# A change to a kernel

A Trainium2 kernel in raw Bass. Each change is traced through the code before it is run; then its result is given, and at the end why.

## The inputs

From the reference program:

~~~python
kernel_name = 'mk_flamingo_gated_d2_seqx_r8_a1b2dc'
~~~

The reference program's inputs, by name, type and shape:

~~~text
x: float32 [16, 128, 256]
ctx_2048: float32 [16, 128, 256]
mask_BxSxS2_ff0: float32 [16, 128, 128]
g_xattn: float32 [2]
g_ffn: float32 [2]
L0_xattn_theta_w: float32 [64, 128]
L0_xattn_theta_b: float32 [64]
L0_xattn_phi_w: float32 [64, 128]
L0_xattn_phi_b: float32 [64]
L0_xattn_g_w: float32 [64, 128]
L0_xattn_g_b: float32 [64]
L0_xattn_ln_gamma: float32 [64, 256]
L0_xattn_ln_beta: float32 [64, 256]
L0_xattn_out_w: float32 [128, 64]
L0_xattn_out_b: float32 [128]
L0_ffn_Wr: float32 [16, 256]
L0_ffn_bias: float32 [16]
L0_ffn_Wg: float32 [16, 256, 128]
L0_ffn_Wu: float32 [16, 256, 128]
L0_ffn_Wd: float32 [16, 128, 256]
L0_ffn_sWg: float32 [256, 128]
L0_ffn_sWu: float32 [256, 128]
L0_ffn_sWd: float32 [128, 256]
L1_xattn_Wq: float32 [256, 256]
L1_xattn_bq: float32 [256]
L1_xattn_Wk: float32 [256, 256]
L1_xattn_bk: float32 [256]
L1_xattn_Wv: float32 [256, 256]
L1_xattn_bv: float32 [256]
L1_ffn_gate_w: float32 [16, 256]
L1_ffn_expert_gate_up: float32 [16, 352, 256]
L1_ffn_expert_down: float32 [16, 256, 176]
L1_ffn_shared_gate_up: float32 [1408, 256]
L1_ffn_shared_down: float32 [256, 704]
L1_ffn_shared_gate_vec: float32 [1, 256]
~~~

## The kernel

This version passes the check below. Parts that the changes do not touch are left out, as marked.

~~~python
from contextlib import ExitStack
import concourse.bass as bass
from concourse import mybir
F32 = mybir.dt.float32
F32R = mybir.dt.float32r
ALU = mybir.AluOpType
ACT = mybir.ActivationFunctionType
AX_X = mybir.AxisListType.X
P = 128
NB, D = 16, 256
DC = D // P
LAT = 64
BLK = 512
NBLK = NB * P // BLK
PER = BLK // P
NE = 16
NCW = NE + 1
NL = NCW + 1
NSENT = 8
GRAIN = 16
WGU, WD = 2 * DC * P, D
WT = WGU + WD
TILES = (17, 28)
TOPK = (2, 4)
TOPK_EPS = 1e-9
LN_EPS = 1e-5
EXPERT = (P, 176)
SLOTS = 4
def gated_blocks(nc, x_in, ctx_in, mask_in, gates_in, ident_in,
                 lat_w, lat_b, lat_out_w, lat_out_b, lat_norm,
                 qkv_w, qk_b, v_b, router_w, router_b, ffn_w, out):
    with ExitStack() as ctx:
        def sb(name, shape, dt=F32):
            return ctx.enter_context(nc.sbuf_tensor(name, shape, dt))
        def sem(name):
            return ctx.enter_context(nc.semaphore(name))
        x = sb("x", [P, NB, D])
        xn_comb = sb("xn_comb", [P, NB * D])
        xn = xn_comb[:, :].rearrange("p (b d) -> p b d", b=NB)
        comb = xn_comb[:, :].rearrange("p (b j n) -> p b j n", b=NBLK, j=2)
        xT_hi = sb("xT_hi", [P, DC, NB * P], F32R)
        xT_lo = sb("xT_lo", [P, DC, NB * P], F32R)
        ctx_accT = sb("ctx_accT", [P, NB * D])
        ctx_sb = ctx_accT[:, :].rearrange("p (b d) -> p b d", b=NB)
        accT = ctx_accT[:, :].rearrange("p (c n) -> p c n", c=DC)
        mask = sb("mask", [P, NB, P])
        ident = sb("ident", [P, P])
        tg = sb("tg", [P, 4])
        mhalf = sb("mhalf", [P, NB])
        ones = sb("ones", [LAT, LAT])
        bn6 = sb("bn6", [P, NB, 6])
        mv = sb("mv", [P, NB, 2])
        ve = sb("ve", [P, NB])
        rstd = sb("rstd", [P, NB])
        lw = sb("lw", [P, 3, LAT])
        lb = sb("lb", [LAT, 3])
        low = sb("low", [LAT, P])
        lob = sb("lob", [P, 1])
        lnorm = sb("lnorm", [LAT, 2, D])
        shared_bufs = sb("shared_bufs", [P, 6656])
        at = [0]
        def part(n, rows=P):
            a = at[0]
            at[0] += n
            return shared_bufs[0:rows, a:a + n]
        thph = [part(2 * D, LAT).rearrange("p (a t) -> p a t", a=2) for _ in range(2)]
        g_sb = [part(2 * LAT) for _ in range(4)]
        txT = [part(2 * LAT) for _ in range(2)]
        p_sb = [part(2 * D).rearrange("p (c s) -> p c s", c=2) for _ in range(2)]
        pT_sb = [part(2 * D) for _ in range(2)]
        tx = [part(D, LAT) for _ in range(4)]
        hu = [part(D, LAT) for _ in range(2)]
        hv = [part(D, LAT) for _ in range(2)]
        hr = [part(D, LAT) for _ in range(2)]
        assert at[0] <= 6656
        at[0] = 0
        QT = [part(DC * BLK).rearrange("p (c n) -> p c n", c=DC) for _ in range(2)]
        KT = [part(DC * BLK).rearrange("p (c n) -> p c n", c=DC) for _ in range(2)]
        V_sb = [part(D) for _ in range(4)]
        sm = [part(P) for _ in range(2)]
        pr = [part(P) for _ in range(2)]
        prT = [part(P) for _ in range(2)]
        assert at[0] <= 6656
        nmx = sb("nmx", [P, 2, 2])
        rs = sb("rs", [P, 4, 2])
        rr = sb("rr", [P, 2, 2])
        tx6 = sb("tx6", [LAT, 2, 6])
        txmv = sb("txmv", [LAT, 2, 2])
        mu = sb("mu", [LAT, 4, 1])
        dmu = sb("dmu", [LAT, 2, 1])
        q2 = sb("q2", [LAT, 2, 1])
        hve = sb("hve", [LAT, 2, 1])
        hrstd = sb("hrstd", [LAT, 2, 1])
        qkv_raw = sb("qkv_raw", [P, 3 * DC * D])
        qkv_hi = sb("qkv_hi", [P, 3 * DC * D], F32R)
        qkv_lo = sb("qkv_lo", [P, 3 * DC * D], F32R)
        qkb = sb("qkb", [P, 2, DC])
        vb = sb("vb", [P, D])
        nmx1 = sb("nmx1", [P, 2, 1])
        rs1 = sb("rs1", [P, 4, 1])
        rr1 = sb("rr1", [P, 2, 1])
        rt1 = sb("rt1", [P, 2, 1])
        rw_raw = sb("rw_raw", [P, 2, DC * NL])
        rw = sb("rw", [P, 2 * DC, 2, NL], F32R)
        rb = sb("rb", [P, NE])
        z = sb("z", [P, PER, NCW])
        ez = sb("ez", [P, PER, NE])
        es = sb("es", [P, PER])
        rowst = sb("rowst", [P, PER])
        rowrc = sb("rowrc", [P, PER])
        probs = sb("probs", [P, PER, NE + NSENT])
        rest = sb("rest", [P, PER, NE + NSENT])
        top8 = sb("top8", [P, PER, 8])
        cw = sb("cw", [P, PER, NCW])
        cwT = sb("cwT", [NCW, 2, BLK])
        cw_rows = [nc.dram_tensor("cw_rows0", (NCW, NB * P), F32, kind="Internal").ap(),
                   nc.dram_tensor("cw_rows1", (TILES[1] * P // GRAIN, NB * P), F32, kind="Internal").ap()]
        w_raw = sb("w_raw", [P, SLOTS, WT])
        w_hi = sb("w_hi", [P, SLOTS, WT], F32R)
        w_lo = sb("w_lo", [P, SLOTS, WT], F32R)
        sg = sb("sg", [P, 2, BLK])
        gu = sb("gu", [P, BLK])
        hh = sb("hh", [P, 2, BLK])
        h_hi = sb("h_hi", [P, 2, BLK], F32R)
        h_lo = sb("h_lo", [P, 2, BLK], F32R)
        bank = [ctx.enter_context(nc.psum_tensor(f"bank{i}", [P, BLK], F32)) for i in range(6)]
        pair_bank = ctx.enter_context(nc.psum_tensor("pair_bank", [P, DC, BLK], F32))
        bank += [pair_bank[:, c, :] for c in range(DC)]
        x_in_ok = [sem(f"x_in_ok{g}") for g in range(NBLK)]
        small_ok, later_ok, out_ok = sem("small_ok"), sem("later_ok"), sem("out_ok")
        ctx_ok = [sem(f"ctx_ok{g}") for g in range(NBLK)]
        tanh_ok, const_ok, rw_hi_ok, rw_lo_ok = sem("tanh_ok"), sem("const_ok"), sem("rw_hi_ok"), sem("rw_lo_ok")
        qkv_hi_ok, qkv_lo_ok = sem("qkv_hi_ok"), sem("qkv_lo_ok")
        N_SMALL = 9
        names = ("stats", "aggr", "var", "rstd", "xn", "xTp", "hi", "lo")
        norm = [dict(zip(names, (sem(f"norm{n}_{s}") for s in names))) for n in range(4)]
        names = ("logits", "z", "centred", "exp", "step", "cw", "cwT", "turned", "stored")
        rout = [dict(zip(names, (sem(f"router{n}_{s}") for s in names))) for n in range(2)]
        names = ("w_hi", "w_lo", "g", "u", "silu", "gu", "h", "h_hi", "h_lo", "down", "summed",
                 "turned", "x")
        ffn = [dict(zip(names, (sem(f"ffn{n}_{s}") for s in names))) for n in range(2)]
        raw_ok = [[sem(f"raw{n}_ok{s}") for s in range(SLOTS)] for n in range(2)]
        comb_ok = [[sem(f"comb{n}_ok{b}") for b in range(NBLK)] for n in range(2)]
        names = ("thph", "thph_sb", "g_sb", "sc", "max", "exp", "rec", "pT", "pT_sb", "txT", "txT_sb", "tx",
                 "tx_sb", "st", "ag", "means", "mu", "d", "q", "var", "rstd", "u", "v", "h", "w", "ctx", "res", "x")
        a0 = dict(zip(names, (sem(f"lat_{s}") for s in names)))
        names = ("vb", "proj", "proj_sb", "v", "v_sb", "sc", "sm", "max", "exp", "rec", "rt", "pT", "pT_sb", "o",
                 "res", "x")
        a1 = dict(zip(names, (sem(f"att_{s}") for s in names)))
        block = ctx.enter_context(nc.Block())
        def rounds_of(layer):
            n = TILES[layer] // SLOTS
            assert TILES[layer] - SLOTS * n <= 1
            return (n, TILES[layer] - SLOTS * n)
        def pair_done(round_, slot):
            return (round_ * 2 + slot // 2 - 1) * 2 * NBLK
        def run(steps, *stages):
            for i in range(steps):
                for lag, stage in stages:
                    if 0 <= i - lag < NB:
                        stage(i - lag)
        def last_of_block(b):
            return b % PER == PER - 1
        FIRST = SLOTS * NBLK
        def final_batches(k):
            a = 2 * (k - FIRST + 2 * NBLK - 2)
            if k == FIRST:
                return list(range(a, NB))
            return list(range(a, a + 2)) if a >= 0 else []
        def first_round(k):
            return k // SLOTS, k % SLOTS, k % SLOTS < 2
        A_STEPS = NB + 14
        A_SPLIT, A_FFN = 6, 19
        LOAD, NORM, LATENTS, SCORES, TURN_P, WEIGH, TURN_TX, MEAN, VAR, OUT = 0, 1, 2, 3, 4, 5, 6, 7, 8, 9
        STATS, XN, TURN_X, LOGITS, TURN_CW = 9, 10, 11, 12, 14
        B_STEPS = NB + 17
        B_SPLIT, B_FFN = 5, 22
        B_SUMS, B_XN, B_TURN, B_PROJ, B_SCORES, B_TURN_P, B_OUT = 0, 1, 2, 3, 10, 11, 12
        B_XN3, B_TURN3, B_LOGITS, B_TURN_CW = 13, 14, 15, 17
        EARLY = A_STEPS - A_FFN
        assert EARLY == B_STEPS - B_FFN and EARLY % 2 == 1
        A_THPH, A_G, A_SCORES, A_P, A_TX, A_TURNTX, A_MEANS, A_OUT = 0, 2, 6, 7, 1, 3, 4, 5
        B_SUM, B_ROWS, B_PROJECT, B_V, B_SC, B_P, B_O = 0, 2, 6, 1, 3, 4, 5
        LOGITS_BANK, CW_BANK = (A_MEANS, B_P), (A_TURNTX, B_V)
        def ffn_bank(n, par):
            return 0 if isinstance(n, int) and n < EARLY else par
        @block.sync
        def _(sp):
            for g in range(NBLK):
                sp.dma_start(x[:, PER * g:PER * g + PER, :],
                             x_in[PER * g:PER * g + PER].rearrange("b p d -> p b d")).then_inc(x_in_ok[g], 16)
                if g == 0:
                    small = [(gates_in, tg), (ident_in, ident), (lat_w, lw), (lat_b, lb), (lat_out_w, low),
                             (lat_out_b, lob), (lat_norm, lnorm), (router_w, rw_raw), (router_b, rb)]
                    assert len(small) == N_SMALL
                    for src, dst in small:
                        sp.dma_start(dst[:], src).then_inc(small_ok, 16)
                sp.dma_start(ctx_sb[:, PER * g:PER * g + PER, :],
                             ctx_in[PER * g:PER * g + PER].rearrange("b p d -> p b d")).then_inc(ctx_ok[g], 16)
            def load_tile(layer, t, slot):
                if not (isinstance(t, int) and t < SLOTS):
                    sp.wait_ge(ffn[layer]["w_lo"], t - SLOTS + 1)
                elif layer == 1:
                    sp.wait_ge(ffn[0]["w_lo"], TILES[0])
                sp.dma_start(w_raw[:, slot, :], ffn_w[layer][t]).then_inc(raw_ok[layer][slot], 16)
            def load_comb(layer, t, blk, j):
                cols = slice(blk * BLK, blk * BLK + BLK)
                if layer == 0:
                    src = cw_rows[0][t, cols].unsqueeze(0).to_broadcast([P, BLK])
                    sp.dma_start(comb[:, blk, j, :], src).then_inc(comb_ok[0][blk], 16)
                else:
                    src = cw_rows[1].rearrange("(t g) n -> t g n", g=P // GRAIN)[t][:, cols]
                    sp.dma_start(comb[:, blk, j, :],
                                 src.unsqueeze(1).to_broadcast([P // GRAIN, GRAIN, BLK]))\
                        .then_inc(comb_ok[1][blk], 16)
            def store_weights(layer, g):
                s = rout[layer]
                sp.wait_ge(s["turned"], g + 1)
                cols = slice(g * BLK, g * BLK + BLK)
                if layer == 0:
                    sp.dma_start(cw_rows[0][:, cols], cwT[:, g % 2, :]).then_inc(s["stored"], 16)
                    stored = 16
                else:
                    n = EXPERT[1] // GRAIN
                    sp.dma_start(cw_rows[1][0:NE * n, cols].rearrange("(e r) n -> e r n", r=n),
                                 cwT[0:NE, g % 2, :].unsqueeze(1).to_broadcast([NE, n, BLK]))\
                        .then_inc(s["stored"], 16)
                    n = TILES[1] * P // GRAIN - NE * n
                    sp.dma_start(cw_rows[1][NE * EXPERT[1] // GRAIN:, cols].unsqueeze(0),
                                 cwT[NE:NCW, g % 2, :].unsqueeze(1).to_broadcast([1, n, BLK]))\
                        .then_inc(s["stored"], 16)
                    stored = 32
                sp.wait_ge(s["stored"], stored * (g + 1))
                sp.wait_ge(norm[1 + 2 * layer]["lo"], PER * g + PER)
                for j in range(2):
                    load_comb(layer, j, g, j)
            def load_later():
                for src, dst in [(qkv_w, qkv_raw[:]), (qk_b, qkb[:]), (v_b, vb[:]),
                                 (mask_in.rearrange("b p k -> p b k"), mask[:])]:
                    sp.dma_start(dst, src).then_inc(later_ok, 16)
            for layer in range(2):
                f = ffn[layer]
                for t in range(SLOTS):
                    load_tile(layer, t, t)
                if layer == 0:
                    load_later()
                for t in range(SLOTS):
                    load_tile(layer, SLOTS + t, t)
                store_weights(layer, 0)
                for u in range(2 * NBLK):
                    sp.wait_ge(f["h"], 2 * u + 2)
                    for j in range(2):
                        load_comb(layer, 2 + u % 2 * 2 + j, u // 2, j)
                    if u % 2 == 0 and u // 2 + 1 < NBLK:
                        store_weights(layer, u // 2 + 1)
                n_round, left = rounds_of(layer)
                def body(i, last):
                    for q in range(2):
                        for b in range(NBLK):
                            more = 2 if not last or q == 0 else left
                            if b == 0 and not last:
                                for j in range(2):
                                    load_tile(layer, i * SLOTS + SLOTS + 2 * q + j, 2 * q + j)
                            elif b == 0 and q == 0 and left:
                                load_tile(layer, n_round * SLOTS, 0)
                            if more:
                                sp.wait_ge(f["h"], i * 4 * NBLK + (q * NBLK + b) * 2 + 2)
                            for j in range(more):
                                load_comb(layer, i * SLOTS + 2 * q + 2 + j, b, j)
                with sp.Fori(1, n_round - 1) as i:
                    body(i, False)
                body(n_round - 1, True)
            for k in range(NB):
                sp.wait_ge(ffn[1]["x"], k + 1)
                sp.dma_start(out[k], x[:, k, :]).then_inc(out_ok, 16)
            sp.wait_ge(out_ok, 16 * NB)
        @block.gpsimd
        def _(pool):
            pool.memset(mhalf[:], -0.5).then_inc(const_ok, 1)
            pool.memset(ones[:], 1.0 / LAT).then_inc(const_ok, 1)
            pool.memset(probs[:], -1.0).then_inc(const_ok, 1)
            pool.wait_ge(const_ok, 3)
            pool.wait_ge(small_ok, 16 * N_SMALL)
            pool.wait_ge(tanh_ok, 1)
            def row_rstd(n):
                def stage(b):
                    pool.wait_ge(norm[n]["var"], b + 1)
                    pool.tensor_tensor(rstd[:, b:b + 1], ve[:, b:b + 1], mhalf[:, 0:1], ALU.pow)\
                        .then_inc(norm[n]["rstd"], 1)
                return stage
            def add_context(b):
                pool.wait_ge(norm[0]["xn"], b + 1)
                pool.wait_ge(ctx_ok[b // PER], 16)
                pool.wait_ge(a0["thph"], b + 1)
                pool.tensor_scalar(ctx_sb[:, b, :], ctx_sb[:, b, :], lob[:, 0:1], tg[:, 0:1], ALU.add, ALU.mult)\
                    .then_inc(a0["ctx"], 1)
                pool.wait_ge(a0["ctx"], b + 1)
                pool.tensor_tensor(x[:, b, :], x[:, b, :], ctx_sb[:, b, :], ALU.add).then_inc(a0["res"], 1)
            def lat_rstd(b):
                pool.wait_ge(a0["var"], b + 1)
                pool.tensor_tensor(hrstd[:, b % 2, :], hve[:, b % 2, :], mhalf[0:LAT, 0:1], ALU.pow)\
                    .then_inc(a0["rstd"], 1)
            run(A_STEPS, (VAR, lat_rstd), (STATS, row_rstd(1)), (LATENTS, add_context), (LOAD, row_rstd(0)))
            pool.wait_ge(later_ok, 16 * 4)
            pool.tensor_scalar(vb[:], vb[:], tg[:, 1:2], None, ALU.mult).then_inc(a1["vb"], 1)
            pool.wait_ge(a1["vb"], 1)
            def add_v_bias(b):
                pool.wait_ge(norm[2]["xn"], b + 1)
                pool.tensor_tensor(x[:, b, :], x[:, b, :], vb[:], ALU.add).then_inc(a1["res"], 1)
            run(B_STEPS, (B_SUMS, row_rstd(2)), (B_XN, add_v_bias), (B_OUT, row_rstd(3)))
        @block.scalar
        def _(act):
            act.wait_ge(small_ok, 16 * N_SMALL)
            act.activation(tg[:], tg[:], ACT.Tanh).then_inc(tanh_ok, 1)
            act.activation(rw[:, :, 0, :], rw_raw[:].rearrange("p l (c n) -> p (l c) n", c=DC),
                           ACT.Copy).then_inc(rw_hi_ok, 1)
            def split_rows(n, src):
                def stage(k):
                    act.wait_ge(norm[n]["xTp"], k + 1)
                    act.activation(xT_hi[:, :, k * P:k * P + P],
                                   bank[src][:, 0:D].rearrange("p (c n) -> p c n", c=DC),
                                   ACT.Copy).then_inc(norm[n]["hi"], 1)
                return stage
            def router_exp(layer):
                def stage(b):
                    if last_of_block(b):
                        g, s = b // PER, rout[layer]
                        act.wait_ge(s["centred"], g + 1)
                        act.activation(ez[:], z[:, :, 0:NE], ACT.Exp).then_inc(s["exp"], 1)
                        if layer == 1:
                            act.activation(es[:], z[:, :, NE], ACT.Exp, scale=-1.0).then_inc(s["exp"], 1)
                return stage
            def router_out(layer):
                def stage(b):
                    if last_of_block(b):
                        g, s = b // PER, rout[layer]
                        act.wait_ge(s["cwT"], g + 1)
                        if g >= 2:
                            act.wait_ge(s["stored"], (16, 32)[layer] * (g - 1))
                        act.activation(cwT[:, g % 2, :], bank[CW_BANK[layer]][0:NCW, :], ACT.Copy).then_inc(s["turned"], 1)
# ... lines 341 to 349 left out
            def silu(layer, n, par, first):
                f = ffn[layer]
                act.wait_ge(f["g"], n + 1)
                if not first:
                    act.wait_ge(f["gu"], n - 1)
                act.activation(sg[:, par, :], bank[ffn_bank(n, par)][:, :], ACT.Silu).then_inc(f["silu"], 1)
            def hidden_high(layer, n, par, first):
                f = ffn[layer]
                act.wait_ge(f["h"], n + 1)
                if not first:
                    act.wait_ge(f["down"], n - 1)
                act.activation(h_hi[:, par, :], hh[:, par, :], ACT.Copy).then_inc(f["h_hi"], 1)
            def early_split(layer):
                def stage(t):
                    if t < SLOTS:
                        split_tile(layer, t, 0, None)
                return stage
            def hidden(layer, n, par):
                silu(layer, n, par, False)
                hidden_high(layer, n, par, False)
            def early(part, layer):
                def stage(k):
                    if k < EARLY - 1:
                        part(layer, k, k % 2, k < 2)
                return stage
# ... lines 375 to 394 left out
            def pT_out(b):
                act.wait_ge(a0["pT"], b + 1)
                if b >= 2:
                    act.wait_ge(a0["txT"], b - 1)
                act.activation(pT_sb[b % 2], bank[A_P][:, :], ACT.Copy).then_inc(a0["pT_sb"], 1)
            def tx_out(b):
                act.wait_ge(a0["tx"], b + 1)
                if b >= 4:
                    act.wait_ge(a0["u"], b - 3)
                act.activation(tx[b % 4], bank[A_TURNTX][0:LAT, 0:D], ACT.Identity, bias=lb[:, 2:3])\
                    .then_inc(a0["tx_sb"], 1)
            def relu(b):
                act.wait_ge(a0["v"], b + 1)
                if b >= 2:
                    act.wait_ge(a0["w"], b - 1)
                act.activation(hr[b % 2], hv[b % 2], ACT.Relu).then_inc(a0["h"], 1)
            run(A_STEPS, (TURN_P, pT_out), (SCORES, exps), (TURN_TX, tx_out), (A_FFN + 1, early(silu, 0)),
                (TURN_X, split_rows(1, A_TX)), (LATENTS, latents_out), (VAR, relu), (LOGITS, router_exp(0)),
                (TURN_CW, router_out(0)), (A_SPLIT, early_split(0)), (A_FFN + 1, early(hidden_high, 0)))
            def experts(layer):
                n_round, left = rounds_of(layer)
# ... lines 416 to 436 left out
            def proj_out(b):
                B, j = b // PER, b % PER
                act.wait_ge(a1["proj"], b + 1)
                if B >= 2:
                    act.wait_ge(a1["sc"], PER * (B - 1))
                act.activation((QT, KT)[j // DC][B % 2][:, j % DC, :], bank[B_PROJECT + j % 2][:, :], ACT.Identity,
                               bias=qkb[:, j // DC, j % DC:j % DC + 1]).then_inc(a1["proj_sb"], 1)
            def v_out(b):
                act.wait_ge(a1["v"], b + 1)
                if b >= 4:
                    act.wait_ge(a1["o"], b - 3)
                act.activation(V_sb[b % 4], bank[B_V][:, 0:D], ACT.Copy).then_inc(a1["v_sb"], 1)
# ... lines 449 to 456 left out
            def prT_out(b):
                act.wait_ge(a1["pT"], b + 1)
                if b >= 2:
                    act.wait_ge(a1["o"], b - 1)
                act.activation(prT[b % 2], bank[B_P][:, 0:P], ACT.Copy).then_inc(a1["pT_sb"], 1)
            run(B_STEPS, (B_FFN + 1, early(silu, 1)), (B_TURN_P, prT_out), (B_SCORES, exp1),
                (B_PROJ + PER - 1, proj_out), (B_SCORES, v_out), (B_TURN, split_rows(2, B_ROWS)),
                (B_TURN3, split_rows(3, B_O)), (B_LOGITS, router_exp(1)), (B_TURN_CW, router_out(1)),
                (B_SPLIT, early_split(1)), (B_FFN + 1, early(hidden_high, 1)))
            experts(1)
        @block.vector
        def _(dve):
# ... lines 469 to 474 left out
            def row_stats(n, ready):
                def stage(b):
                    s = norm[n]
                    ready(b)
                    dve.bn_stats(bn6[:, b, :], x[:, b, :]).then_inc(s["stats"], 1)
                return stage
            def row_aggregate(n):
                def stage(b):
                    s = norm[n]
                    dve.wait_ge(s["stats"], b + 1)
                    dve.bn_aggr(mv[:, b, :], bn6[:, b, :]).then_inc(s["aggr"], 1)
                return stage
            def normalise(n):
                def stage(b):
                    s = norm[n]
                    dve.wait_ge(s["rstd"], b + 1)
                    dve.tensor_scalar(xn[:, b, :], x[:, b, :], mv[:, b, 0:1], rstd[:, b:b + 1],
                                      ALU.subtract, ALU.mult).then_inc(s["xn"], 1)
                return stage
            def split_rows(n, src):
                def stage(k):
                    dve.wait_ge(norm[n]["hi"], k + 1)
                    dst = slice(k * P, k * P + P)
                    dve.tensor_tensor(xT_lo[:, :, dst], bank[src][:, 0:D].rearrange("p (c n) -> p c n", c=DC),
                                      xT_hi[:, :, dst].bitcast(F32), ALU.subtract).then_inc(norm[n]["lo"], 1)
                return stage
            def row_eps(n):
                def stage(b):
                    dve.wait_ge(norm[n]["aggr"], b + 1)
                    dve.tensor_scalar(ve[:, b:b + 1], mv[:, b, 1:2], LN_EPS, None, ALU.add)\
                        .then_inc(norm[n]["var"], 1)
                return stage
            def stepper(layer):
                done = [0]
                def step(ins):
                    done[0] += 1
                    ins.then_inc(rout[layer]["step"], 1)
                    dve.wait_ge(rout[layer]["step"], done[0])
                return step
            steps_of = [stepper(0), stepper(1)]
            def wide(v):
                return v.unsqueeze(2).to_broadcast([P, PER, NE])
# ... lines 517 to 542 left out
                def stage(b):
                    if not last_of_block(b):
                        return
                    dve.wait_ge(s["exp"], (1 + layer) * (b // PER + 1))
                    step(dve.tensor_reduce(rowst[:], ez[:], AX_X, ALU.add))
                    step(dve.reciprocal(rowrc[:], rowst[:]))
                    step(dve.tensor_tensor(probs[:, :, 0:NE], ez[:], wide(rowrc[:]), ALU.mult))
# ... lines 550 to 578 left out
            def split_tile(layer, t, slot):
                f = ffn[layer]
                dve.wait_ge(f["w_hi"], t + 1)
                dve.tensor_tensor(w_lo[:, slot, :], w_raw[:, slot, :], w_hi[:, slot, :].bitcast(F32),
                                  ALU.subtract).then_inc(f["w_lo"], 1)
# ... lines 584 to 608 left out
            def hidden_low(layer, n, par):
                f = ffn[layer]
                dve.wait_ge(f["h_hi"], n + 1)
                dve.tensor_tensor(h_lo[:, par, :], hh[:, par, :], h_hi[:, par, :].bitcast(F32),
                                  ALU.subtract).then_inc(f["h_lo"], 1)
            def first_hidden(layer, k):
                blk, slot, opening = first_round(k)
                hidden(layer, k, k % 2, k < 2, (blk, k % 2), 32 if opening else 64)
            def first_sum_and_low(layer, k):
                if k >= 2 and k % 2 == 0:
                    u = k // 2 - 1
                    add_sum(layer, k, u // 2, opens=u % 2 == 0)
                hidden_low(layer, k, k % 2)
            def add_ffn(layer, src):
                def stage(k):
                    f = ffn[layer]
                    dve.wait_ge(f["turned"], k + 1)
                    dve.scalar_tensor_tensor(x[:, k, :], bank[src(k)][:, 0:D], tg[:, 2 + layer:3 + layer],
                                             x[:, k, :], ALU.mult, ALU.add).then_inc(f["x"], 1)
                return stage
            def early_split(layer):
                def stage(t):
                    if t < SLOTS:
                        split_tile(layer, t, t)
                return stage
            def early(part, layer):
                def stage(k):
                    if k < EARLY - 1:
                        part(layer, k)
                return stage
            def maxes(b):
                dve.wait_ge(a0["sc"], b + 1)
                if b >= 2:
                    dve.wait_ge(a0["exp"], 2 * (b - 1))
                dve.tensor_reduce(nmx[:, b % 2, :], bank[A_SCORES][:, :].rearrange("p (c s) -> p c s", c=2), AX_X,
                                  ALU.max, negate=True).then_inc(a0["max"], 1)
            def sums(b):
                dve.wait_ge(a0["exp"], 2 * (b + 1))
                dve.reciprocal(rr[:, b % 2, :], rs[:, b % 4, :]).then_inc(a0["rec"], 1)
# ... lines 648 to 656 left out
            def tx_stats(b):
                dve.wait_ge(a0["tx_sb"], b + 1)
                dve.bn_stats(tx6[:, b % 2, :], tx[b % 4]).then_inc(a0["st"], 1)
            def tx_aggregate(b):
                dve.wait_ge(a0["st"], b + 1)
                if b >= 2:
                    dve.wait_ge(a0["means"], b - 1)
                dve.bn_aggr(txmv[:, b % 2, :], tx6[:, b % 2, :]).then_inc(a0["ag"], 1)
            def tx_mean(b):
                dve.wait_ge(a0["means"], b + 1)
                dve.tensor_copy(mu[:, b % 4, :], bank[A_MEANS][0:LAT, 0:1]).then_inc(a0["mu"], 1)
            def tx_deviation(b):
                dve.wait_ge(a0["mu"], b + 1)
                dve.tensor_tensor(dmu[:, b % 2, :], txmv[:, b % 2, 0:1], mu[:, b % 4, :], ALU.subtract)\
                    .then_inc(a0["d"], 1)
            def tx_square(b):
                dve.wait_ge(a0["d"], b + 1)
                if b >= 2:
                    dve.wait_ge(a0["means"], b)
                dve.scalar_tensor_tensor(q2[:, b % 2, :], dmu[:, b % 2, :], dmu[:, b % 2, :],
                                         txmv[:, b % 2, 1:2], ALU.mult, ALU.add).then_inc(a0["q"], 1)
            def tx_var(b):
                dve.wait_ge(a0["means"], b + 2)
                if b >= 2:
                    dve.wait_ge(a0["rstd"], b - 1)
                dve.tensor_scalar(hve[:, b % 2, :], bank[A_MEANS][0:LAT, 1:2], LN_EPS, None, ALU.add)\
                    .then_inc(a0["var"], 1)
            def tx_centred(b):
                dve.wait_ge(a0["mu"], b + 1)
                dve.scalar_tensor_tensor(hu[b % 2], tx[b % 4], mu[:, b % 4, :], lnorm[:, 0, :],
                                         ALU.subtract, ALU.mult).then_inc(a0["u"], 1)
            def tx_scaled(b):
                dve.wait_ge(a0["rstd"], b + 1)
                dve.wait_ge(a0["u"], b + 1)
                if b >= 2:
                    dve.wait_ge(a0["h"], b - 1)
                dve.scalar_tensor_tensor(hv[b % 2], hu[b % 2], hrstd[:, b % 2, :], lnorm[:, 1, :],
                                         ALU.mult, ALU.add).then_inc(a0["v"], 1)
            def lat_add(b):
                dve.wait_ge(a0["w"], b + 1)
                dve.wait_ge(a0["res"], b + 1)
                dve.scalar_tensor_tensor(x[:, b, :], bank[A_OUT][:, 0:D], tg[:, 0:1], x[:, b, :],
                                         ALU.mult, ALU.add).then_inc(a0["x"], 1)
            run(A_STEPS, (SCORES, maxes), (WEIGH, weigh_out), (MEAN, tx_mean), (VAR, tx_var), (MEAN, tx_deviation),
                (VAR, tx_centred), (MEAN, tx_square), (A_FFN + 1, early(first_hidden, 0)),
                (LOGITS + 1, router_top(0)), (TURN_X, split_rows(1, A_TX)), (VAR, tx_scaled),
                (LOGITS, router_logits(0)), (OUT, lat_add),
                (LOAD, row_stats(0, lambda b: dve.wait_ge(x_in_ok[b // PER], 16))), (TURN_TX, tx_stats),
                (LOAD, row_aggregate(0)), (STATS, row_stats(1, lambda b: dve.wait_ge(a0["x"], b + 1))),
                (TURN_TX, tx_aggregate), (NORM, normalise(0)), (LOAD, row_eps(0)), (STATS, row_aggregate(1)), (SCORES, sums), (STATS, row_eps(1)), (XN, normalise(1)),
                (LOGITS, router_probs(0)), (A_SPLIT, early_split(0)), (A_FFN + 1, early(first_sum_and_low, 0)))
            def experts(layer):
                n_round, left = rounds_of(layer)
# ... lines 710 to 745 left out
            def masked(b):
                dve.wait_ge(a1["sc"], b + 1)
                if b >= 2:
                    dve.wait_ge(a1["exp"], b - 1)
                dve.scalar_tensor_tensor(sm[b % 2], bank[B_SC][:, 0:P], float(D) ** -0.5, mask[:, b, :],
                                         ALU.mult, ALU.add).then_inc(a1["sm"], 1)
            def masked_max(b):
                dve.wait_ge(a1["sm"], b + 1)
                dve.tensor_reduce(nmx1[:, b % 2, :], sm[b % 2], AX_X, ALU.max, negate=True).then_inc(a1["max"], 1)
            def att_scale(b):
                dve.wait_ge(a1["exp"], b + 1)
                dve.reciprocal(rr1[:, b % 2, :], rs1[:, b % 4, :]).then_inc(a1["rec"], 1)
                dve.wait_ge(a1["rec"], b + 1)
                dve.tensor_scalar(rt1[:, b % 2, :], rr1[:, b % 2, :], tg[:, 1:2], None, ALU.mult)\
                    .then_inc(a1["rt"], 1)
            def att_add(b):
                dve.wait_ge(a1["rt"], b + 1)
                dve.wait_ge(a1["o"], b + 1)
                dve.wait_ge(a1["res"], b + 1)
                dve.scalar_tensor_tensor(x[:, b, :], bank[B_O][:, 0:D], rt1[:, b % 2, :], x[:, b, :],
                                         ALU.mult, ALU.add).then_inc(a1["x"], 1)
            run(B_STEPS, (B_FFN + 1, early(first_hidden, 1)), (B_OUT, att_add),
                (B_SUMS, add_ffn(0, lambda k: B_SUM)), (B_SCORES, masked),
                (B_OUT, row_stats(3, lambda b: dve.wait_ge(a1["x"], b + 1))),
# ... lines 770 to 772 left out
                (B_TURN, split_rows(2, B_ROWS)), (B_TURN_P, att_scale), (B_LOGITS, router_logits(1)), (B_TURN3, split_rows(3, B_O)),
                (B_LOGITS, router_probs(1)), (B_SPLIT, early_split(1)), (B_FFN + 1, early(first_sum_and_low, 1)))
            experts(1)
            for k in final_batches(FIRST - 1) + final_batches(FIRST):
                add_ffn(1, lambda k: 4 + k % 2)(k)
        @block.tensor
        def _(pe):
            def mm3(dst, w, xv, start=True, stop=True):
                pe.matmul(dst, w[0], xv[0], start=start, stop=False)
                pe.matmul(dst, w[0], xv[1], start=False, stop=False)
                return pe.matmul(dst, w[1], xv[0], start=False, stop=stop)
            def mm3c(dst, ws, xs):
                for c in range(len(ws)):
                    last = mm3(dst, ws[c], xs[c], start=c == 0, stop=c == len(ws) - 1)
                return last
            def xT(c, a, b):
                return (xT_hi[:, c, a:b], xT_lo[:, c, a:b])
            def turn_rows(n, dst, bank_free):
                def stage(k):
                    s = norm[n]
                    pe.wait_ge(s["xn"], k + 1)
                    if k >= 1:
                        pe.wait_ge(s["lo"], k)
                    bank_free(k)
                    for c in range(DC):
                        last = pe.transpose(bank[dst][:, c * P:c * P + P], xn[:, k, c * P:c * P + P], ident[:])
                    last.then_inc(s["xTp"], 1)
                return stage
            def turn_sums(layer, k, dst):
                for c in range(DC):
                    last = pe.transpose(bank[dst][:, c * P:c * P + P], accT[:, c, k * P:k * P + P], ident[:])
                last.then_inc(ffn[layer]["turned"], 1)
            def logits(layer, bank_free):
                def stage(b):
                    s = rout[layer]
                    pe.wait_ge(norm[1 + 2 * layer]["lo"], b + 1)
                    if b % PER == 0 and b >= PER:
                        pe.wait_ge(s["z"], b // PER)
                    bank_free(b)
                    dst = bank[LOGITS_BANK[layer]]
                    o = 128 + b % PER * 2 * NL
                    for c in range(DC):
                        hi, lo = xT(c, b * P, b * P + P)
                        w = rw[:, layer * DC + c, :, :]
                        pe.matmul(dst[:, o:o + 2 * NL], hi, w.rearrange("p h n -> p (h n)"), start=c == 0, stop=False)
                        last = pe.matmul(dst[:, o:o + NL], lo, w[:, 0, :], start=False, stop=c == DC - 1)
                    if last_of_block(b):
                        last.then_inc(s["logits"], 1)
                return stage
            def turn_weights(layer, bank_free):
                def stage(b):
                    if not last_of_block(b):
                        return
                    s = rout[layer]
                    pe.wait_ge(s["cw"], b // PER + 1)
                    bank_free(b)
                    for k in range(PER):
                        last = pe.transpose(bank[CW_BANK[layer]][0:NCW, k * P:k * P + P], cw[:, k, :], ident[:])
                    last.then_inc(s["cwT"], 1)
                return stage
            def blocks_before(step, lag):
                return max(0, min(NBLK, (step - lag) // PER))
            def gate_up(layer, n, blk, slot, par, first, tile):
                f = ffn[layer]
                if tile is not None:
                    pe.wait_ge(f["w_lo"], tile + 1)
                x4 = [xT(c, blk * BLK, blk * BLK + BLK) for c in range(DC)]
                early = isinstance(n, int) and n < EARLY
                if not first:
                    pe.wait_ge(f["silu"], n if early else n - 1)
                mm3c(bank[ffn_bank(n, par)][:, :], [(w_hi[:, slot, c * P:c * P + P], w_lo[:, slot, c * P:c * P + P])
                                       for c in range(DC)], x4).then_inc(f["g"], 1)
                if not first:
                    pe.wait_ge(f["gu"], n if early else n - 1)
                mm3c(bank[2 + ffn_bank(n, par)][:, :], [(w_hi[:, slot, (DC + c) * P:(DC + c) * P + P],
                                            w_lo[:, slot, (DC + c) * P:(DC + c) * P + P])
                                           for c in range(DC)], x4).then_inc(f["u"], 1)
            def down(layer, n, slot, par, opens, closes, unit, first):
                f = ffn[layer]
                pe.wait_ge(f["h_lo"], n + 1)
                if opens and not first:
                    pe.wait_ge(f["summed"], unit)
                for c in range(DC):
                    a = WGU + c * P
                    last = mm3(pair_bank[:, c, :], (w_hi[:, slot, a:a + P], w_lo[:, slot, a:a + P]),
                               (h_hi[:, par, :], h_lo[:, par, :]), start=opens, stop=closes)
                last.then_inc(f["down"], 1)
            def first_gate_up(layer, k):
                blk, slot, _ = first_round(k)
                gate_up(layer, k, blk, slot, k % 2, k == 0, slot if k < SLOTS else None)
            def first_down(layer, k):
                down(layer, k, k % SLOTS, k % 2, k % 2 == 0, k % 2 == 1, k // 2, k == 0)
            def final_rows(k):
                units = TILES[1] // 2 * NBLK
                pe.wait_ge(ffn[1]["summed"], units - NBLK + k // PER + 1)
                if k >= 2:
                    pe.wait_ge(ffn[1]["x"], k - 1)
                turn_sums(1, k, 4 + k % 2)
            def early_ffn(layer, banks_free):
                def stage(k):
                    if k < EARLY:
                        if k == 0:
                            banks_free()
                        if k >= 2:
                            first_down(layer, k - 2)
                        first_gate_up(layer, k)
                return stage
            def latents(b):
                pe.wait_ge(norm[0]["xn"], b + 1)
                if b % PER == 0:
                    pe.wait_ge(ctx_ok[b // PER], 16)
                if b >= 1:
                    pe.wait_ge(a0["thph_sb"], 2 * b)
                    pe.wait_ge(a0["g_sb"], b)
                pe.matmul(bank[A_THPH][0:LAT, 0:D], lw[:, 0, :], ctx_sb[:, b, :], start=True, stop=True)
                pe.matmul(bank[A_THPH][0:LAT, D:2 * D], lw[:, 1, :], xn[:, b, :], start=True, stop=True)
                for c in range(2):
                    last = pe.matmul(bank[A_G][:, c * LAT:c * LAT + LAT], xn[:, b, c * P:c * P + P], lw[:, 2, :],
                                     start=True, stop=True)
                last.then_inc(a0["thph"], 1)
            def scores(b):
                pe.wait_ge(a0["thph_sb"], 2 * (b + 1))
                if b >= 1:
                    pe.wait_ge(a0["exp"], 2 * b)
                for c in range(2):
                    last = pe.matmul(bank[A_SCORES][:, c * D:c * D + D], thph[b % 2][:, 0, c * P:c * P + P],
                                     thph[b % 2][:, 1, :], start=True, stop=True)
                last.then_inc(a0["sc"], 1)
            def turn_p(b):
                pe.wait_ge(a0["exp"], 2 * (b + 1))
                if b >= 1:
                    pe.wait_ge(a0["pT_sb"], b)
                for j in range(2):
                    for c in range(2):
                        last = pe.transpose(bank[A_P][:, j * D + c * P:j * D + c * P + P],
                                            p_sb[b % 2][:, c, j * P:j * P + P], ident[:])
                last.then_inc(a0["pT"], 1)
            def weigh(b):
                pe.wait_ge(a0["pT_sb"], b + 1)
                pe.wait_ge(a0["g_sb"], b + 1)
                if b >= 1:
                    pe.wait_ge(a0["txT_sb"], b)
                if b + WEIGH - TURN_X >= 1:
                    pe.wait_ge(norm[1]["lo"], b + WEIGH - TURN_X)
                for c in range(2):
                    for j in range(2):
                        last = pe.matmul(bank[A_TX][:, c * LAT:c * LAT + LAT],
                                         pT_sb[b % 2][:, j * D + c * P:j * D + c * P + P],
                                         g_sb[b % 4][:, j * LAT:j * LAT + LAT], start=j == 0, stop=j == 1)
                last.then_inc(a0["txT"], 1)
            def turn_tx(b):
                pe.wait_ge(a0["txT_sb"], b + 1)
                if b >= 1:
                    pe.wait_ge(a0["tx_sb"], b)
                if turned := blocks_before(b + TURN_TX, TURN_CW):
                    pe.wait_ge(rout[0]["turned"], turned)
                for c in range(2):
                    last = pe.transpose(bank[A_TURNTX][0:LAT, c * P:c * P + P], txT[b % 2][:, c * LAT:c * LAT + LAT],
                                        ident[:])
                last.then_inc(a0["tx"], 1)
            def means(b):
                if b >= 1:
                    pe.wait_ge(a0["q"], b)
                    pe.wait_ge(a0["mu"], b)
                if b >= 2:
                    pe.wait_ge(a0["var"], b - 1)
                if read := blocks_before(b + MEAN, LOGITS):
                    pe.wait_ge(rout[0]["z"], read)
                if b < NB:
                    pe.wait_ge(a0["ag"], b + 1)
                if b >= 1:
                    last = pe.matmul(bank[A_MEANS][0:LAT, 1:2], ones[:], q2[:, (b - 1) % 2, :], start=True, stop=True)
                if b < NB:
                    last = pe.matmul(bank[A_MEANS][0:LAT, 0:1], ones[:], txmv[:, b % 2, 0:1], start=True, stop=True)
                last.then_inc(a0["means"], 1)
                if b == NB - 1:
                    means(NB)
            def lat_out(b):
                pe.wait_ge(a0["h"], b + 1)
                if b >= 1:
                    pe.wait_ge(a0["x"], b)
                pe.matmul(bank[A_OUT][:, 0:D], low[:], hr[b % 2], start=True, stop=True).then_inc(a0["w"], 1)
            def rows_bank_free(k):
                pe.wait_ge(a0["txT_sb"], min(k + TURN_X - WEIGH + 1, NB))
            def logits_bank_free(b):
                pe.wait_ge(a0["var"], min(b + LOGITS - MEAN, NB))
                pe.wait_ge(a0["mu"], min(b + LOGITS - MEAN + 1, NB))
            def weights_bank_free(b):
                pe.wait_ge(a0["tx_sb"], min(b + TURN_CW - TURN_TX + 1, NB))
            pe.wait_ge(small_ok, 16 * N_SMALL)
            pe.wait_ge(const_ok, 3)
            pe.wait_ge(rw_lo_ok, 1)
            def early_banks_free0():
                pe.wait_ge(a0["thph_sb"], 2 * NB)
                pe.wait_ge(a0["g_sb"], NB)
                pe.wait_ge(a0["exp"], 2 * NB)
                pe.wait_ge(a0["pT_sb"], NB)
            run(A_STEPS, (SCORES, scores), (TURN_P, turn_p), (MEAN, means), (WEIGH, weigh), (TURN_TX, turn_tx),
                (TURN_X, turn_rows(1, A_TX, rows_bank_free)), (LATENTS, latents),
                (TURN_CW, turn_weights(0, weights_bank_free)), (OUT, lat_out),
                (LOGITS, logits(0, logits_bank_free)), (A_FFN, early_ffn(0, early_banks_free0)))
            def experts(layer):
                n_round, left = rounds_of(layer)
                first_down(layer, EARLY - 2)
                for k in range(EARLY - 1, FIRST):
                    if k + 1 < FIRST:
                        first_gate_up(layer, k + 1)
                    else:
                        gate_up(layer, FIRST, 0, 0, 0, False, SLOTS)
                    first_down(layer, k)
                def body(i, last):
                    for k in range(FIRST):
                        n = i * FIRST + k
                        q, m = (k + 1) // (2 * NBLK), (k + 1) % (2 * NBLK)
                        if q < 2:
                            slot = 2 * q + m % 2
                            gate_up(layer, n + 1, m // 2, slot, m % 2, False,
                                    i * SLOTS + slot if m < 2 else None)
                        elif not last or left:
                            gate_up(layer, n + 1, 0, 0, 0, False, i * SLOTS + SLOTS)
                        q, m = k // (2 * NBLK), k % (2 * NBLK)
                        down(layer, n, 2 * q + m % 2, k % 2, m % 2 == 0, m % 2 == 1,
                             i * 2 * NBLK + k // 2, False)
                        if last and layer == 1:
                            for b in final_batches(k):
                                final_rows(b)
                with pe.Fori(1, n_round - 1) as i:
                    body(i, False)
                body(n_round - 1, True)
                for m in range(left * NBLK):
                    n = n_round * 4 * NBLK + m
                    if m + 1 < left * NBLK:
                        gate_up(layer, n + 1, m + 1, 0, (m + 1) % 2, False, None)
                    down(layer, n, 0, m % 2, True, True, n_round * 2 * NBLK + m, False)
                return n_round * 2 * NBLK + left * NBLK
            pe.wait_ge(norm[1]["lo"], NB)
            pe.wait_ge(rout[0]["turned"], NBLK)
            units = experts(0)
            def wqkv(j, c, a, b):
                o = (j * DC + c) * D
                return (qkv_hi[:, o + a:o + b], qkv_lo[:, o + a:o + b])
            def sums_to_rows(k):
                pe.wait_ge(ffn[0]["summed"], units)
                if k >= 1:
                    pe.wait_ge(ffn[0]["x"], k)
                turn_sums(0, k, B_SUM)
            def project(b):
                B, j = b // PER, b % PER
                pe.wait_ge(norm[2]["lo"], PER * B + PER)
                if b >= 2:
                    pe.wait_ge(a1["proj_sb"], b - 1)
                a = j % DC * P
                mm3c(bank[B_PROJECT + j % 2][:, :], [wqkv(j // DC, c, a, a + P) for c in range(DC)],
                     [xT(c, B * BLK, B * BLK + BLK) for c in range(DC)]).then_inc(a1["proj"], 1)
            def values(b):
                if b >= 1:
                    pe.wait_ge(a1["v_sb"], b)
                if turned := blocks_before(b + B_SCORES, B_TURN_CW):
                    pe.wait_ge(rout[1]["turned"], turned)
                mm3c(bank[B_V][:, 0:D], [xT(c, b * P, b * P + P) for c in range(DC)],
                     [wqkv(2, c, 0, D) for c in range(DC)]).then_inc(a1["v"], 1)
            def scores1(b):
                B, o = b // PER, b % PER * P
                pe.wait_ge(a1["proj_sb"], PER * (B + 1))
                if b >= 1:
                    pe.wait_ge(a1["sm"], b)
                for c in range(DC):
                    last = pe.matmul(bank[B_SC][:, 0:P], QT[B % 2][:, c, o:o + P], KT[B % 2][:, c, o:o + P],
                                     start=c == 0, stop=c == DC - 1)
                last.then_inc(a1["sc"], 1)
            def turn_p1(b):
                step = b + B_TURN_P
                pe.wait_ge(a1["exp"], b + 1)
                if b >= 1:
                    pe.wait_ge(a1["pT_sb"], b)
                if read := blocks_before(step, B_LOGITS):
                    pe.wait_ge(rout[1]["z"], read)
                pe.transpose(bank[B_P][:, 0:P], pr[b % 2], ident[:]).then_inc(a1["pT"], 1)
            def weigh1(b):
                pe.wait_ge(a1["pT_sb"], b + 1)
                pe.wait_ge(a1["v_sb"], b + 1)
                if b >= 1:
                    pe.wait_ge(a1["x"], b)
                if (turned := b + B_OUT - B_TURN3) >= 1:
                    pe.wait_ge(norm[3]["lo"], turned)
                pe.matmul(bank[B_O][:, 0:D], prT[b % 2], V_sb[b % 4], start=True, stop=True).then_inc(a1["o"], 1)
            def logits1_bank_free(b):
                pe.wait_ge(a1["pT_sb"], min(b + B_LOGITS - B_TURN_P + 1, NB))
            def weights1_bank_free(b):
                pe.wait_ge(a1["v_sb"], min(b + B_TURN_CW - B_SCORES + 1, NB))
            pe.wait_ge(qkv_lo_ok, 1)
            def rows3_bank_free(k):
                pe.wait_ge(a1["x"], min(k + B_TURN3 - B_OUT + 1, NB))
            def early_banks_free1():
                pe.wait_ge(ffn[0]["x"], NB)
                pe.wait_ge(norm[2]["lo"], NB)
                pe.wait_ge(a1["proj_sb"], NB)
            run(B_STEPS, (B_OUT, weigh1), (B_SUMS, sums_to_rows), (B_SCORES, scores1), (B_TURN_P, turn_p1),
                (B_TURN, turn_rows(2, B_ROWS, lambda k: None)), (B_PROJ + PER - 1, project), (B_SCORES, values),
                (B_TURN3, turn_rows(3, B_O, rows3_bank_free)), (B_LOGITS, logits(1, logits1_bank_free)),
                (B_TURN_CW, turn_weights(1, weights1_bank_free)), (B_FFN, early_ffn(1, early_banks_free1)))
            pe.wait_ge(rout[1]["turned"], NBLK)
            pe.wait_ge(a1["sm"], NB)
            experts(1)
            for k in final_batches(FIRST):
                final_rows(k)
def _tiles(gate, up, down, np):
    n = gate.shape[0] // P
    def turned(w):
        return w.reshape(n, P, DC, P).transpose(0, 3, 2, 1).reshape(n, P, DC * P)
    return np.ascontiguousarray(np.concatenate([turned(gate), turned(up), down.reshape(n, P, D)], axis=2))
def kernel(**inputs):
    import numpy as np
    import concourse.bacc as _bacc
    from concourse import mybir as _mybir
    from concourse.bass_utils import run_bass_kernel_spmd as _run
    a = {k: np.asarray(v) for k, v in inputs.items()}
    c = np.ascontiguousarray
    def wide(v):
        return c(np.broadcast_to(v.reshape(1, -1), (P, v.size)))
    def chunks(w):
        return w.T.reshape(DC, P, -1).transpose(1, 0, 2)
    def router_cols(w):
        return np.concatenate([w, np.zeros((NL - w.shape[0], D), w.dtype)])
    g0 = np.concatenate([a["L0_ffn_Wg"].transpose(0, 2, 1).reshape(-1, D), a["L0_ffn_sWg"].T])
    u0 = np.concatenate([a["L0_ffn_Wu"].transpose(0, 2, 1).reshape(-1, D), a["L0_ffn_sWu"].T])
    d0 = np.concatenate([a["L0_ffn_Wd"].reshape(-1, D), a["L0_ffn_sWd"]])
    egu, sgu = a["L1_ffn_expert_gate_up"], a["L1_ffn_shared_gate_up"]
    I, SI = egu.shape[1] // 2, sgu.shape[0] // 2
    pad = np.zeros((TILES[1] * P - NE * I - SI, D), egu.dtype)
    g1 = np.concatenate([egu[:, :I].reshape(-1, D), sgu[:SI], pad])
    u1 = np.concatenate([egu[:, I:].reshape(-1, D), sgu[SI:], pad])
    d1 = np.concatenate([a["L1_ffn_expert_down"].transpose(0, 2, 1).reshape(-1, D), a["L1_ffn_shared_down"].T, pad])
    arrays = {
        "x_in": c(a["x"]),
        "ctx_in": c(a["ctx_2048"]),
        "mask_in": c(a["mask_BxSxS2_ff0"]),
        "gates_in": wide(np.concatenate([a["g_xattn"], a["g_ffn"]])),
        "ident_in": np.eye(P, dtype=np.float32),
        "lat_w": c(np.stack([a["L0_xattn_theta_w"].T, a["L0_xattn_phi_w"].T, a["L0_xattn_g_w"].T], axis=1)),
        "lat_b": c(np.stack([a["L0_xattn_theta_b"], a["L0_xattn_phi_b"], a["L0_xattn_g_b"]], axis=1)),
        "lat_out_w": c(a["L0_xattn_out_w"].T),
        "lat_out_b": c(a["L0_xattn_out_b"].reshape(P, 1)),
# ... lines 1116 to 1128 left out
    ap = {n: nc.dram_tensor(n, v.shape, _mybir.dt.from_np(v.dtype), kind="ExternalInput").ap()
          for n, v in arrays.items()}
    out = nc.dram_tensor("out", (NB, P, D), _mybir.dt.float32, kind="ExternalOutput").ap()
# ... lines 1132 to 1136 left out
~~~

## The check

Each version is built for the chip and then run in the instruction-level simulator with its race detector on. The run must end, and the outputs must be finite and agree with the reference within bounds. A version can fail by a data race, a semaphore race, a deadlock, NaN or inf, wrong values, a read of memory that it has not written, or a refusal by the build. The simulator fills memory that was never written with NaN and refuses most reads of bytes that still belong to an earlier tile. The race detector takes semaphore waits and drains, with what follows from them, as order. Queue order serves between TensorE's matmuls and transposes, except in the row-tile case below; on another engine it does not order a compute instruction's write after an earlier compute instruction's read, whatever the distance. It also counts as data races, when nothing orders them, two engines on one PSUM bank and 32-partition quadrant, reads included; two matmuls from different row tiles of one tiling mode into one bank and quadrant; and two Pool instructions in which different Q7 cores both read or both write the same 16 partitions, the cores being counted from each operand's start partition. A wait on an engine's compute instruction covers its earlier compute instructions. Most reads of SBUF or PSUM bytes last written under another tensor's name are refused, padding included.

## Change 1, to the kernel above

~~~diff
--- before.py
+++ after.py
@@ -170,11 +170,11 @@
         def first_round(k):
             return k // SLOTS, k % SLOTS, k % SLOTS < 2
         A_STEPS = NB + 14
-        A_SPLIT, A_FFN = 6, 19
+        A_SPLIT, A_FFN = 6, 21
         LOAD, NORM, LATENTS, SCORES, TURN_P, WEIGH, TURN_TX, MEAN, VAR, OUT = 0, 1, 2, 3, 4, 5, 6, 7, 8, 9
         STATS, XN, TURN_X, LOGITS, TURN_CW = 9, 10, 11, 12, 14
         B_STEPS = NB + 17
-        B_SPLIT, B_FFN = 5, 22
+        B_SPLIT, B_FFN = 5, 24
         B_SUMS, B_XN, B_TURN, B_PROJ, B_SCORES, B_TURN_P, B_OUT = 0, 1, 2, 3, 10, 11, 12
         B_XN3, B_TURN3, B_LOGITS, B_TURN_CW = 13, 14, 15, 17
         EARLY = A_STEPS - A_FFN
@@ -945,6 +945,7 @@
                 if b < NB:
                     last = pe.matmul(bank[A_MEANS][0:LAT, 0:1], ones[:], txmv[:, b % 2, 0:1], start=True, stop=True)
                 last.then_inc(a0["means"], 1)
+            def last_means(b):
                 if b == NB - 1:
                     means(NB)
             def lat_out(b):
@@ -967,7 +968,7 @@
                 pe.wait_ge(a0["g_sb"], NB)
                 pe.wait_ge(a0["exp"], 2 * NB)
                 pe.wait_ge(a0["pT_sb"], NB)
-            run(A_STEPS, (SCORES, scores), (TURN_P, turn_p), (MEAN, means), (WEIGH, weigh), (TURN_TX, turn_tx),
+            run(A_STEPS, (SCORES, scores), (TURN_P, turn_p), (MEAN, means), (MEAN + 1, last_means), (WEIGH, weigh), (TURN_TX, turn_tx),
                 (TURN_X, turn_rows(1, A_TX, rows_bank_free)), (LATENTS, latents),
                 (TURN_CW, turn_weights(0, weights_bank_free)), (OUT, lat_out),
                 (LOGITS, logits(0, logits_bank_free)), (A_FFN, early_ffn(0, early_banks_free0)))
~~~

### Trace

1. Hunks.
   - `A_FFN` goes 19 → 21 and `B_FFN` 22 → 24. This moves the early FFN stages (banks 0, 2, 6, 7; semaphores g, silu, gu, h, down) and resizes `EARLY`.
   - `means` loses its tail; a new `last_means(b)` holds `if b == NB - 1: means(NB)`.
   - The PE `run` list gains `(MEAN + 1, last_means)` after `means`. It touches bank 4, q2 and `a0["means"]`.

2. Constants. `A_STEPS` = 30 gives `EARLY` = 9; `B_STEPS` = 33 gives 33-24 = 9. The assert on equality and oddness holds. PE runs k = 0..8 at A steps 21..29 and B steps 24..32. ACT and DVE run k = 0..7 one step later, at 22..29 and 25..32. All fit.

3. Handover to `experts`. PE resumes with `first_down(layer, 7)`, then k = 8..15, so no index is skipped or repeated. Gate 8 uses bank 0 (8 < 9). Gate 9 uses banks 1 and 3 after silu >= 8, and PE has already waited `norm[1]["lo"]` 16 and `rout[0]["turned"]` 4. Gate 10 returns to bank 0 with silu >= 9 and to bank 2 with gu >= 9, which covers n = 8. Layer 1 waits turned 4 and `a1["sm"]` 16. Early sums cover k = 2, 4, 6, units 0..2; unit 3 falls to the ACT/DVE `experts`, whose lines are left out, as are `add_sum` and `hidden`.

4. When does means(NB) run? `last_means(15)` is at step 15+8 = 23, inside the 30 steps. It waits q >= 16, mu >= 16, var >= 15, and `blocks_before(23, 12)` = 11//4 = 2, so z >= 2. Logits done before step 23 reach b = 10, so the finished blocks are 0 and 1: the value fits. The increments total 17, as `tx_var(15)` needs (`b + 2`).

5. Is bank 4 raced at the tail? Logits write columns 128 on; `tx_var` and `tx_mean` read columns 0 and 1 in the same quadrants, and the PSUM page of the Trainium skill counts that as a collision whatever the columns. At step 22 logits(10) waits var >= 15 and mu >= 16, every read enabled so far. `tx_var(15)` waits means >= 17, incremented at step 23, after logits(10) in PE order; that page has matmuls complete in program order. At step 23 means(NB) precedes logits(11), which waits var >= min(16,16) = 16. Both sides are ordered.

6. What would the old placement have met? means(NB) at step 22 would release `tx_var(15)` beside logits(10), with only var >= 15 awaited. Formerly the early sum at DVE step 22 (k = 2) followed PE's down there; that stage is now at step 24. The moved call supplies the order lost by the shift.

7. Does means(NB) disturb accumulation? `start=True` clears bits over bank 4, quadrants 0-1, but each logits stage opens and closes its group within one stage. Data stay, so finished columns survive.

8. Can the new step 23 deadlock? means(NB) needs `tx_square(15)`, DVE step 22, which comes before `first_hidden(0)` there. PE step 22's early gate 1 needs silu 1 (ACT step 22, fed by g at PE step 21) and gu 1 (DVE step 22). The printed DVE stages before it need means 16, issued earlier in PE step 22. PE step 23 `first_down(0)` needs h_lo 1, at the end of DVE step 22; `lat_add(13)` on the way needs w 14, issued before PE's early stage. No cycle shows.

9. SP and the router. `router_out` for g = 3 at ACT step 29 waits stored >= 32, from `store_weights(0, 1)`, which follows h >= 2 (DVE step 23) and turned 2 (ACT step 21). Hidden k = 4 at step 26 gets block 1 from that call; k = 6 at step 28 follows u = 2 at h >= 6 (step 27). No wait points forward.

10. Layer 1 banks. Bank 4: logits wait pT_sb >= b+5, including the current `turn_p1`, and `turn_p1` waits z. Bank 1: `turn_weights` waits v_sb >= b+8, and values(15) waits turned >= 2. Bank 5: `rows3_bank_free` waits x >= k+3, and `weigh1` waits lo >= b-2. None leans on the early stage. Banks 0, 2, 6, 7 are released by `early_banks_free1`, whose producers end at step 21.

11. Data for later gates. k = 4 reads xT block 1 at A step 25 and k = 8 reads block 2 at step 29; earlier logits waits on `lo` cover both. Shifting later only adds margin.

12. Forecast: no fault found in the printed lines. The riskiest access is `tx_var(15)` on bank 4, closed by `pe.wait_ge(a0["var"], min(b + LOGITS - MEAN, NB))` together with its own means >= 17. The residual risk is the unseen ACT/DVE `experts` at `EARLY` = 9. A pass is expected.

Verdict before the run: it passes the check (chance of passing: 86 in 100).

### Result

The version passed the check.

## Why change 1 passed

A near version failed with a data race:

~~~text
PsumBankConflict: PSUM bank conflict (core 0): DVE READ(bank4) and the earlier PE WRITE(bank4) both use PSUM bank 4, partitions 0-31, and nothing orders them: the earlier instruction is PE instruction #390 and engine DVE is only synchronized with PE instructions through #386.
Prior Instruction I-6051 :  PE Matmult out=[dt.float32@bank4_set+200:[[512, 128], [1, 18]]] in=[dt.float32r@rw_set+36:[[144, 128], [1, 18]], dt.float32r@xT_lo_set+3328:[[4096, 128], [1, 128]]] start_tensor_calc=False stop_tensor_calc=True tile_size=(128, 128) tile_position=(0, 0) 
[cut]
~~~

From that version to this one:

~~~diff
--- before.py
+++ after.py
@@ -946,4 +946,5 @@
                     last = pe.matmul(bank[A_MEANS][0:LAT, 0:1], ones[:], txmv[:, b % 2, 0:1], start=True, stop=True)
                 last.then_inc(a0["means"], 1)
+            def last_means(b):
                 if b == NB - 1:
                     means(NB)
@@ -968,5 +969,5 @@
                 pe.wait_ge(a0["exp"], 2 * NB)
                 pe.wait_ge(a0["pT_sb"], NB)
-            run(A_STEPS, (SCORES, scores), (TURN_P, turn_p), (MEAN, means), (WEIGH, weigh), (TURN_TX, turn_tx),
+            run(A_STEPS, (SCORES, scores), (TURN_P, turn_p), (MEAN, means), (MEAN + 1, last_means), (WEIGH, weigh), (TURN_TX, turn_tx),
                 (TURN_X, turn_rows(1, A_TX, rows_bank_free)), (LATENTS, latents),
                 (TURN_CW, turn_weights(0, weights_bank_free)), (OUT, lat_out),
~~~

The tightest spot is PSUM bank 4. `tx_var(15)` reads column 1 while logits write from column 128, in the same quadrants. The check counts two engines on one bank and quadrant as a race, and the Trainium skill's PSUM page calls it a hardware error.

In the near version `means(NB)` is issued at step 22, before `logits(10)`. That satisfies `tx_var(15)`'s line `dve.wait_ge(a0["means"], b + 2)` (17 for b = 15), yet `logits(10)` awaits only var >= min(10 + 12 - 7, 16) = 15. The message's matmul is `logits(10)`: `bank4_set+200` is 128 + 2·36, and `xT_lo_set+3328` is 2048 + 10·128. The part of the message shown names no DVE instruction, but `tx_var(15)` is the only printed DVE read of bank 4 that `logits(10)` does not await and that does not await `logits(10)`. DVE synchronized only through #386 likely reflects `lat_add(13)` waiting for `lat_out(13)`, four matmuls before #390.

`(MEAN + 1, last_means)` issues the seventeenth increment at step 23, after `logits(10)`. `tx_var(15)` then follows that write, and `logits(11)` waits for var >= 16. At `A_FFN` = 19, protection likely came from DVE's step-22 sum waiting on PE's later down; `add_sum` is left out.

The trace in hindsight. The forecast was right, and steps 4 to 6 decided it: they name `tx_var(15)` against `logits(10)`, the wait of 15 that misses it, and the seventeenth increment after `logits(10)`. Recounted: `EARLY` 9 in both layers, z >= 2 at step 23, var 15 then 16, stored 32, pT_sb b+5, v_sb b+8. Step 6's account of the old cover rests on the left-out `add_sum`; the near run agrees with it but does not print that wait. Step 3 leaves the ACT and DVE `experts` unseen, and the pass settles that doubt and step 8's deadlock question for the simulator only. Behaviour on a chip: not run.

To carry over. When a pipeline stage is shifted later, look for a cross-engine bank order that the old stage supplied incidentally, especially at the last trip; recount which increment releases each reader and what the queue issues after it.
